# A change to a kernel

A Trainium2 kernel in Tile. Each change is traced through the code before it is run; then its result is given, and at the end why.

## The inputs

The reference program's inputs, by name, type and shape:

~~~text
x: float32 [64, 256, 320]
ctx_2048: float32 [64, 77, 512]
fside_S_0: float32 [256]
L0_xattn_Wq: float32 [320, 320]
L0_xattn_Wk: float32 [320, 512]
L0_xattn_Wv: float32 [320, 512]
L0_xattn_Wk_ip: float32 [320, 512]
L0_xattn_Wv_ip: float32 [320, 512]
L0_xattn_Wo: float32 [320, 320]
L0_xattn_bo: float32 [320]
L1_xattn_W_q: float32 [320, 320]
L1_xattn_W_k: float32 [512, 320]
L1_xattn_W_v: float32 [512, 320]
L1_xattn_W_k_ip: float32 [512, 320]
L1_xattn_W_v_ip: float32 [512, 320]
L1_xattn_W_out: float32 [320, 320]
L1_xattn_b_out: float32 [320]
~~~

## The kernel

This version passes the check below.

~~~python
from contextlib import ExitStack
import concourse.bass as bass
import concourse.tile as tile
from concourse import mybir
from concourse.masks import make_identity
from concourse._compat import with_exitstack
F32 = mybir.dt.float32
AF = mybir.ActivationFunctionType
ALU = mybir.AluOpType
AX = mybir.AxisListType
PSUM = bass.MemoryType.PSUM
H = 20
D = 16
C = 320
E = 512
S = 256
T = 77
NIP = 4
TT = T - NIP
P = 128
KE = E // P
PAD = 32
CP = H * PAD
HALF = 64
GV = T + D + 1
M = 64
GR = GV - M
R0, R1 = T - M, TT - M
QR = 32
SLOTS = H + 4
UNITS = (((0, 0), (0, 1), (1, 0), (1, 1), (2, 0)), ((2, 0), (0, 0), (0, 1), (1, 0), (1, 1)))
BU = len(UNITS[0])
PLACES = (16, 0, 24, 8, 32)
HT = H - 4
NU = 2 * BU
LAG = NU + 3
SCALE = D**-0.5
SEM = 0.5
EPS = 1e-12
def keep_order(tc, first):
    before = {}
    kept = {mybir.EngineType.PE, mybir.EngineType.Activation, mybir.EngineType.DVE, mybir.EngineType.Pool}
    for n, ins in enumerate(list(tc.nc.cur_bb.bb.instructions)):
        if ins.engine not in kept and not (ins.engine == mybir.EngineType.SP and n < first):
            continue
        if ins.engine in before:
            tc.add_manual_dep(
                ins, before[ins.engine].name,
                mybir.DependencyInfo(mybir.DependencyClass.NoSync, mybir.DependencyReason.DATA),
                reason="keep_order",
            )
        before[ins.engine] = ins
@with_exitstack
def tile_two_cross_attentions(ctx: ExitStack, tc: tile.TileContext, a: dict, out: bass.AP):
    nc = tc.nc
    x_in, c_in, cip_in = a["x"], a["ctx"], a["ctx_ip"]
    NB = x_in.shape[1] // S
    NP = NB // 2
    S2 = 2 * S
    const = ctx.enter_context(tc.tile_pool(name="const", bufs=1))
    big = ctx.enter_context(tc.tile_pool(name="big", bufs=2))
    sp = ctx.enter_context(tc.tile_pool(name="sp", bufs=2))
    small = ctx.enter_context(tc.tile_pool(name="small", bufs=4))
    psc = ctx.enter_context(tc.tile_pool(name="psc", bufs=1, space=PSUM))
    dram = ctx.enter_context(tc.tile_pool(name="dram", bufs=1, space=bass.MemoryType.DRAM))
    ptr = ctx.enter_context(tc.tile_pool(name="ptr", bufs=2, space=PSUM))
    pms = ctx.enter_context(tc.tile_pool(name="pms", bufs=2, space=PSUM))
    def load_chan(name, queue):
        w = const.tile([P, 4, C], F32, tag=name, name=name)
        nc.vector.memset(w[HALF:, 2, :], 0.0)
        nc.vector.memset(w[:HALF, 3, :], 0.0)
        queue.dma_start(w[:, :2, :], a[name][: 2 * P, :].rearrange("(i p) c -> p i c", p=P))
        for b in range(2):
            queue.dma_start(w[b * HALF : (b + 1) * HALF, 2 + b, :], a[name][2 * P :, :])
        return w
    def load_out(name, queue):
        w = const.tile([P, 4, C], F32, tag=name, name=name)
        nc.vector.memset(w[HALF:, 2, :], 0.0)
        nc.vector.memset(w[:HALF, 3, :], 0.0)
        rows = a[name].rearrange("(h d) c -> h d c", d=PAD)[:, :D, :]
        for i in range(2):
            queue.dma_start(w[:, i, :], rows[8 * i : 8 * i + 8])
        for b in range(2):
            queue.dma_start(w[b * HALF : (b + 1) * HALF, 2 + b, :], rows[HT:])
        return w
    def load_ctx_weight(name, queue, into=None):
        w = const.tile([P, KE, C], F32, tag=name, name=name) if into is None else into
        queue.dma_start(w, a[name].rearrange("(k p) c -> p k c", p=P))
        return w
    def load_bias(name, queue):
        w = const.tile([P, 3], F32, tag=name, name=name)
        queue.dma_start(w[:, :2], a[name][: 2 * P, :].rearrange("(i p) o -> p (i o)", p=P))
        for b in range(2):
            queue.dma_start(w[b * HALF : (b + 1) * HALF, 2:], a[name][2 * P :, :])
        return w
    cts, xts = {}, {}
    def load_context(p):
        ct = cts[p] = big.tile([P, KE, 2, T], F32, tag="ct", name=f"ct{p}", bufs=3)
        nc.sync.dma_start(
            ct.rearrange("p k b t -> p k (b t)"),
            c_in[:, 2 * p * T : 2 * (p + 1) * T].rearrange("(k p) t -> p k t", p=P),
        )
    def channels(tag, name, bufs):
        t = big.tile([P, 2 * S2 + S], F32, tag=tag, name=name, bufs=bufs)
        return t[:, : 2 * S2].rearrange("p (i t) -> p i t", i=2), t[:, 2 * S2 :]
    def load_x(p, queue=nc.sync):
        main, last = xts[p] = channels("x", f"x{p}", 4)
        t0 = p * S2
        queue.dma_start(main, x_in[: 2 * P, t0 : t0 + S2].rearrange("(i p) t -> p i t", p=P))
        for b in range(2):
            queue.dma_start(last[b * HALF : (b + 1) * HALF, :], x_in[2 * P :, t0 + b * S : t0 + (b + 1) * S])
    wv, wq, wo, bo = [None] * 2, [None] * 2, [None] * 2, [None] * 2
    cfs = {}
    def load_rows(i):
        r0 = i * P
        n = min(P, NB * T - r0)
        cf = cfs[i] = sp.tile([P, KE, P], F32, tag="cf", name=f"cf{i}")
        nc.sync.dma_start(cf[:, :, :n], c_in[:, r0 : r0 + n].rearrange("(k p) t -> p k t", p=P))
    def key_columns(l, c0, c1):
        return a[f"wk{l}"].rearrange("(k p) c -> p k c", p=P)[:, :, c0:c1]
    wk = [const.tile([P, KE, 2 * P], F32, tag=f"wk{l}", name=f"wk{l}") for l in range(2)]
    wk_last = const.tile([P, KE, P], F32, tag="wk_last", name="wk_last")
    nc.sync.dma_start(wk[0][:, :, :P], key_columns(0, 0, P))
    load_context(0)
    nc.sync.dma_start(wk[0][:, :, P:], key_columns(0, P, 2 * P))
    for l in range(2):
        nc.sync.dma_start(wk_last[:, :, l * HALF : (l + 1) * HALF], key_columns(l, 2 * P, C))
    wq[0] = load_chan("wq0", nc.scalar)
    load_x(0, nc.scalar)
    load_rows(0)
    wv[0], wv[1] = load_ctx_weight("wv0", nc.sync), load_ctx_weight("wv1", nc.sync)
    load_rows(1)
    nc.sync.dma_start(wk[1], key_columns(1, 0, 2 * P))
    wkip = big.tile([P, KE, C], F32, tag="x", name="wkip", bufs=4)
    wvip = big.tile([P, KE, C], F32, tag="x", name="wvip", bufs=4)
    cip = big.tile([P, 2 * S2 + S], F32, tag="aT1", name="cip", bufs=1)
    cip = cip[:, : KE * NIP * NB].rearrange("p (k t) -> p k t", k=KE)
    smask = const.tile([P, 2], F32, tag="smask", name="smask")
    def load_more(g):
        queue = nc.sync
        if g == 1:
            queue.dma_start(cip, cip_in.rearrange("(k p) t -> p k t", p=P))
            load_ctx_weight("wkip1", queue, wkip)
        elif g == 3:
            load_ctx_weight("wvip1", queue, wvip)
        elif g == 5:
            wo[0], bo[0] = load_out("wo0", queue), load_bias("bo0", queue)
        elif g == 6:
            wq[1] = load_chan("wq1", queue)
        elif g == 8:
            wo[1], bo[1] = load_out("wo1", queue), load_bias("bo1", queue)
            queue.dma_start(smask, a["smask"])
    ident = const.tile([P, P], F32, tag="ident", name="ident")
    make_identity(nc, ident)
    ones = const.tile([P, P], F32, tag="ones", name="ones")
    nc.vector.memset(ones, 1.0)
    def blocks(name, rows, n, width):
        m = const.tile([P, n], F32, tag=name, name=name)
        nc.gpsimd.memset(m, 1.0)
        nc.gpsimd.affine_select(
            out=m[:rows], in_=m[:rows], pattern=[[-width, n]], compare_op=ALU.is_ge,
            fill=0.0, base=0, channel_multiplier=1,
        )
        nc.gpsimd.affine_select(
            out=m[:rows], in_=m[:rows], pattern=[[width, n]], compare_op=ALU.is_ge,
            fill=0.0, base=width - 1, channel_multiplier=-1,
        )
        return m
    head_mask = blocks("head_mask", P, 8, D)
    for n in (4, 2):
        nc.gpsimd.tensor_add(head_mask[:, :n], head_mask[:, :n], head_mask[:, n : 2 * n])
    ip_mask = blocks("ip_mask", HT * NIP, HT, NIP)
    half = blocks("half", P, 2, M)
    rest0 = blocks("rest0", 8 * R0, 8, R0)
    rest1 = const.tile([P, 4, 2], F32, tag="rest1", name="rest1")
    nc.gpsimd.memset(rest1, 1.0)
    for sign in (1, -1):
        nc.gpsimd.affine_select(
            out=rest1, in_=rest1, pattern=[[-sign * QR, 4], [-sign * R1, 2]], compare_op=ALU.is_ge,
            fill=0.0, base=0 if sign > 0 else R1 - 1, channel_multiplier=sign,
        )
    for n in (2, 1):
        nc.gpsimd.tensor_add(rest1[:, :n], rest1[:, :n], rest1[:, n : 2 * n])
    rest1 = rest1[:, 0]
    gv = [const.tile([P, 3, 4, GV], F32, tag=f"gv{b}", name=f"gv{b}") for b in range(2)]
    gr = [const.tile([P, 3, 2, GR], F32, tag=f"gr{b}", name=f"gr{b}") for b in range(2)]
    for b in range(2):
        nc.vector.memset(gv[b][:, :, :, GV - 1 :], 1.0)
        nc.vector.memset(gr[b], 0.0)
        nc.gpsimd.tensor_copy(
            gr[b][:, :, :, GR - 1 :], rest1.unsqueeze(1).unsqueeze(3).broadcast_to([P, 3, 2, 1])
        )
    v_rest = [const.tile([P, C], F32, tag=f"v_rest{b}", name=f"v_rest{b}") for b in range(2)]
    g_rest = [const.tile([P, R0], F32, tag=f"g_rest{b}", name=f"g_rest{b}") for b in range(2)]
    for t in (*v_rest, *g_rest):
        nc.vector.memset(t, 0.0)
    parts1 = [const.tile([P, 5, 2, M], F32, tag=f"parts1{i}", name=f"parts1{i}") for i in range(3)]
    for t in parts1:
        nc.vector.memset(t[:, 4], 0.0)
    vip_rows = dram.tile([NIP * NB, C], F32, tag="vip_rows", name="vip_rows")
    v_rows = {}
    kipT = const.tile([P, 3, NIP * NB], F32, tag="kipT", name="kipT")
    rip = const.tile([P, NIP * NB], F32, tag="rip", name="rip")
    def image_keys(i):
        ps = pms.tile([P, 512], F32, tag="ms", name=f"kip_ps{i}")
        for k in range(KE):
            for r0, r1 in ((0, P),) if i < 2 else ((0, HALF), (HALF, P)):
                nc.tensor.matmul(
                    ps[r0:r1, : NIP * NB], wkip[:, k, i * P : min((i + 1) * P, C)], cip[:, k, :],
                    start=(k == 0), stop=(k == KE - 1),
                )
        nc.scalar.copy(kipT[:, i, :], ps[:, : NIP * NB])
    def image_rows():
        for r0 in range(0, NIP * NB, P):
            n = min(P, NIP * NB - r0)
            ps = pms.tile([P, 512], F32, tag="ms", name=f"vip_ps{r0}")
            for k in range(KE):
                nc.tensor.matmul(
                    ps[:n, :C], cip[:, k, r0 : r0 + n], wvip[:, k, :], start=(k == 0), stop=(k == KE - 1)
                )
            rows = small.tile([P, C], F32, tag="vm", name=f"vip_rows{r0}", bufs=1)
            nc.scalar.copy(rows[:n], ps[:n, :C])
            nc.sync.dma_start(vip_rows[r0 : r0 + n, :], rows[:n])
    def image_norms():
        sq = wkip.rearrange("p k c -> p (k c)")[:, : KE * NIP * NB].rearrange("p (k t) -> p k t", k=KE)
        nc.vector.tensor_mul(sq, cip, cip)
        ps = pms.tile([P, 512], F32, tag="ms", name="ss_ps")
        for k in range(KE):
            nc.tensor.matmul(ps[:, : NIP * NB], ones, sq[:, k, :], start=(k == 0), stop=(k == KE - 1))
        nc.vector.tensor_scalar_max(rip, ps[:, : NIP * NB], EPS * EPS)
        nc.scalar.activation(rip, rip, AF.Sqrt)
        nc.vector.reciprocal(rip, rip)
    kTs, kbds, qs, vips, aTs = {}, {}, {}, {}, {}
    def keys(l, p, i):
        nt = (T, TT)[l]
        if i == 0:
            kTs[l] = big.tile([P, 2, 2, T], F32, tag=f"kT{l}", name=f"kT{l}_{p}", bufs=1)
        ps = pms.tile([P, 512], F32, tag="ms", name=f"k_ps{l}_{p}_{i}")
        pv = ps[:, : 2 * nt].rearrange("p (b t) -> p b t", b=2)
        for k in range(KE):
            nc.tensor.matmul(
                pv, wk[l][:, k, i * P : (i + 1) * P], cts[p][:, k, :, :nt], start=(k == 0), stop=(k == KE - 1)
            )
        nc.scalar.copy(kTs[l][:, i, :, :nt], pv)
    def last_keys(p):
        ps = pms.tile([P, 512], F32, tag="ms", name=f"kl_ps{p}")
        pv = ps[:, : 2 * T].rearrange("p (b t) -> p b t", b=2)
        for k in range(KE):
            nc.tensor.matmul(pv, wk_last[:, k, :], cts[p][:, k], start=(k == 0), stop=(k == KE - 1))
        for l in range(2):
            nt = (T, TT)[l]
            kl = kls[l, p] = big.tile([P, 2, T], F32, tag=f"kl{l}", name=f"kl{l}_{p}", bufs=1 + l)
            own, other = (slice(h * HALF, (h + 1) * HALF) for h in (l, 1 - l))
            nc.scalar.copy(kl[own, :, :nt], pv[own, :, :nt])
            nc.sync.dma_start(kl[other, :, :nt], kl[own, :, :nt])
    kls = {}
    def place_image_keys(p):
        k = kipT[:, :, 2 * p * NIP : 2 * (p + 1) * NIP].rearrange("p i (b t) -> p i b t", b=2)
        nc.gpsimd.tensor_copy(kTs[1][:, :, :, TT:], k[:, :2])
        nc.gpsimd.tensor_copy(kls[1, p][:, :, TT:], k[:, 2])
    def keys_by_head(l, p, b):
        kbd = kbds[l, b] = big.tile([P, 3, 2, T], F32, tag=f"kbd{l}", name=f"kbd{l}_{p}_{b}")
        for i, k in ((slice(0, 2), kTs[l][:, :, b, :]), (slice(2, 3), kls[l, p][:, b : b + 1, :])):
            full = [P, k.shape[1], 2, T]
            nc.gpsimd.tensor_tensor(
                kbd[:, i], k.unsqueeze(2).broadcast_to(full),
                head_mask[:, :2].unsqueeze(1).unsqueeze(3).broadcast_to(full), ALU.mult,
            )
    stage = {}
    def value_rows(i, l):
        n = min(P, NB * T - i * P)
        if l == 0:
            stage[i] = sp.tile([P, 2, C], F32, tag="vs", name=f"vs{i}", bufs=1)
        ps = pms.tile([P, 512], F32, tag="ms", name=f"v_ps{l}_{i}")
        for k in range(KE):
            nc.tensor.matmul(ps[:n, :C], cfs[i][:, k, :n], wv[l][:, k, :], start=(k == 0), stop=(k == KE - 1))
        nc.scalar.copy(stage[i][:n, l, :], ps[:n, :C])
        if l:
            v_rows[i] = dram.tile([P, 2, C], F32, tag="v_rows", name=f"v_rows{i}", bufs=8)
            nc.sync.dma_start(v_rows[i][:n], stage[i][:n])
            if (i + 2) * P < NB * T:
                load_rows(i + 2)
    def from_rows(to, l, p, b, t0, t1):
        r0 = (2 * p + b) * T
        at, end = r0 + t0, r0 + t1
        while at < end:
            i, r = divmod(at, P)
            n = min(P - r, end - at)
            o = at - r0 - t0
            nc.sync.dma_start(to[o : o + n, :], v_rows[i][r : r + n, l, :])
            at += n
    v0s = {}
    fetched = {}
    def values(l, p, b):
        nt = (T, TT)[l]
        rem = nt - M
        vm = small.tile([P, C], F32, tag="vm", name=f"vm{l}_{p}_{b}", bufs=1)
        vr = v_rest[b] if l else small.tile([8 * rem, C], F32, tag="vr", name=f"vr{p}_{b}", bufs=1)
        for e in range(2):
            from_rows(vm[e * M : (e + 1) * M, :], l, p, b, 0, M)
        for i in range(8):
            r = i // 2 * QR + i % 2 * rem if l else i * rem
            from_rows(vr[r : r + rem, :], l, p, b, M, nt)
        fetched[l] = (vm, vr)
    def place_values(l, p, b):
        rem = (T, TT)[l] - M
        vm, vr = fetched[l]
        if l:
            for j in range(2):
                rows = slice(j * M, (j + 1) * M)
                for part in range(2):
                    nc.gpsimd.tensor_copy(
                        gv[b][rows, part, :, T : T + D].rearrange("p (e a) d -> p e a d", e=2),
                        vm[rows, 8 * D * part : 8 * D * (part + 1)].rearrange(
                            "p (a j e d) -> p j e a d", a=2, j=2, e=2
                        )[:, j],
                    )
                nc.gpsimd.tensor_copy(
                    gv[b][rows, 2, :, T : T + D].rearrange("p (e a) d -> p e a d", e=2),
                    vm[rows, HT * D + j * QR : HT * D + (j + 1) * QR]
                    .rearrange("p (e d) -> p e d", e=2).unsqueeze(2).broadcast_to([M, 2, 2, D]),
                )
            for r in range(4):
                rows = slice(r * QR, (r + 1) * QR)
                full = [QR, 2, 2, D]
                nc.gpsimd.tensor_tensor(
                    gr[b][rows, :2, :, T - M : T - M + D],
                    vr[rows, : HT * D].rearrange("p (i r e d) -> p r i e d", i=2, r=4, e=2)[:, r],
                    rest1[rows].unsqueeze(1).unsqueeze(3).broadcast_to(full), ALU.mult,
                )
                c0 = HT * D + r % 2 * QR
                nc.gpsimd.tensor_tensor(
                    gr[b][rows, 2, :, T - M : T - M + D], vr[rows, c0 : c0 + QR].rearrange("p (e d) -> p e d", e=2),
                    rest1[rows].unsqueeze(2).broadcast_to([QR, 2, D]), ALU.mult,
                )
            return
        v0, vr0 = v0s[b] = (
            small.tile([P, H // 2, 2, D], F32, tag="v0", name=f"v0_{p}_{b}", bufs=2),
            small.tile([8 * rem, SLOTS, D], F32, tag="vr0", name=f"vr0_{p}_{b}", bufs=2),
        )
        nc.gpsimd.tensor_tensor(
            v0, vm.rearrange("p (j e d) -> p j e d", e=2, d=D),
            half.unsqueeze(1).unsqueeze(3).broadcast_to([P, H // 2, 2, D]), ALU.mult,
        )
        n = 8 * rem
        v = vr[:n].rearrange("p (h d) -> p h d", d=D)
        nc.gpsimd.tensor_tensor(
            vr0[:, :16].rearrange("p (i g) d -> p i g d", g=8),
            v[:, :16].rearrange("p (i g) d -> p i g d", g=8),
            rest0[:n].unsqueeze(1).unsqueeze(3).broadcast_to([n, 2, 8, D]), ALU.mult,
        )
        nc.gpsimd.tensor_tensor(
            vr0[:, 16:].rearrange("p (i g) d -> p i g d", g=4),
            v[:, 16:].unsqueeze(1).broadcast_to([n, 2, 4, D]),
            rest0[:n].rearrange("p (i g) -> p i g", g=4).unsqueeze(3).broadcast_to([n, 2, 4, D]), ALU.mult,
        )
    def image_values(p, b):
        n, r0 = HT * NIP, (2 * p + b) * NIP
        vip = vips[p, b] = big.tile([n, 2 * P], F32, tag="vip", name=f"vip{p}_{b}", bufs=3)
        for h in range(HT):
            nc.sync.dma_start(vip[h * NIP : (h + 1) * NIP, :], vip_rows[r0 : r0 + NIP, : 2 * P])
    def place_image_values(p, b):
        n, vip = HT * NIP, vips[p, b]
        v = vip.rearrange("p (h d) -> p h d", d=D)
        nc.gpsimd.tensor_tensor(v, v, ip_mask[:n].unsqueeze(2).broadcast_to([n, HT, D]), ALU.mult)
    def last_image_values(p, b):
        r0 = (2 * p + b) * NIP
        v = vips[p, b, "last"] = small.tile([P, NIP, HALF], F32, tag="vlast", name=f"vlast{p}_{b}", bufs=1)
        nc.sync.dma_start(v, vip_rows[r0 : r0 + NIP, 2 * P :].unsqueeze(0).broadcast_to([P, NIP, HALF]))
    grams = {}
    def gram(p, b):
        ct = cts[p]
        ps = pms.tile([P, 512], F32, tag="ms", name=f"g_ps{p}_{b}")
        for k in range(KE):
            nc.tensor.matmul(ps[:TT, :T], ct[:, k, b, :TT], ct[:, k, b, :], start=(k == 0), stop=(k == KE - 1))
        r = rip[:TT, (2 * p + b) * NIP : (2 * p + b + 1) * NIP]
        g = small.tile([P, T], F32, tag="gram", name=f"gram{p}_{b}", bufs=2)
        rows = small.tile([TT, R0], F32, tag="gram_rest", name=f"gram_rest{p}_{b}", bufs=2)
        nc.scalar.copy(g[:M, :M], ps[:M, :M])
        nc.scalar.copy(rows, ps[:TT, M:T])
        nc.gpsimd.tensor_mul(rows[:, R1:], rows[:, R1:], r)
        nc.gpsimd.tensor_scalar_mul(g[:M, M:TT], rows[:M, :R1], 2.0)
        nc.gpsimd.tensor_copy(g[:M, TT:], rows[:M, R1:])
        nc.sync.dma_start(g[M:, :], g[:M, :])
        gx = g_rest[b]
        for i in range(8):
            r0 = i // 2 * QR + i % 2 * R1
            nc.sync.dma_start(gx[r0 : r0 + R1, :], rows[M:TT, :])
        grams[b] = g
    def place_gram(b):
        g, gx = grams[b], g_rest[b]
        nc.gpsimd.tensor_copy(
            gv[b][:, :, :, :T], g.unsqueeze(1).unsqueeze(1).broadcast_to([P, 3, 4, T])
        )
        full = [P, 3, 2, R0]
        nc.gpsimd.tensor_tensor(
            gr[b][:, :, :, :R0], gx.unsqueeze(1).unsqueeze(1).broadcast_to(full),
            rest1.unsqueeze(1).unsqueeze(3).broadcast_to(full), ALU.mult,
        )
    def halves(name, w, src):
        main, last = src
        ps = [pms.tile([P, 2, S], F32, tag="ms", name=f"{name}_{b}") for b in range(2)]
        for b in range(2):
            for k in range(2):
                for m in range(2):
                    nc.tensor.matmul(
                        ps[b][:, m, :], w[:, k, m * P : (m + 1) * P], main[:, k, b * S : (b + 1) * S],
                        start=(k == 0 and m == 0), stop=False,
                    )
        def rest():
            for m in range(2):
                for b in range(2):
                    rows = slice(b * HALF, (b + 1) * HALF)
                    nc.tensor.matmul(
                        ps[b][:, m, :], w[rows, 2 + b, m * P : (m + 1) * P], last[rows, :],
                        start=False, stop=(m == 1),
                    )
            return ps
        return rest
    held = {}
    def last_queries(l, p):
        main, last = xts[p]
        ps = pms.tile([P, 512], F32, tag="ms", name=f"q_ps{l}_{p}_2")
        to = [ps[s * HALF : (s + 1) * HALF, :S].rearrange("p (b t) -> p b t", b=2) for s in range(2)]
        for i in range(2):
            for s in range(2):
                nc.tensor.matmul(
                    to[s], wq[l][:, i, C - HALF :],
                    main[:, i, :].rearrange("p (b s t) -> p b s t", b=2, s=2)[:, :, s, :],
                    start=(i == 0), stop=False,
                )
        def rest():
            for b in range(2):
                for s in range(2):
                    nc.tensor.matmul(
                        to[s][:, b, :], wq[l][:, 2 + b, C - HALF :], last[:, s * P : (s + 1) * P],
                        start=False, stop=(b == 1),
                    )
            q = qs[l, p, 2] = big.tile([P, 2, P], F32, tag=f"q{l}2", name=f"q{l}_{p}_2", bufs=1)
            nc.scalar.copy(q.rearrange("p b t -> p (b t)"), ps[:, :S])
        return rest
    def queries(l, p):
        rest = halves(f"q_ps{l}_{p}", wq[l], xts[p])
        def end():
            ps = rest()
            q = big.tile([P, 2, S2], F32, tag=f"q{l}", name=f"q{l}_{p}", bufs=2 - l)
            for m in range(2):
                qs[l, p, m] = q[:, m, :]
            return [lambda b=b: nc.scalar.copy(q[:, :, b * S : (b + 1) * S], ps[b]) for b in range(2)]
        held["q"] = end
    def project(l, p):
        rest = halves(f"o_ps{l}_{p}", wo[l], aTs[l, p])
        def end():
            ps = rest()
            def out_of(m):
                to = xts[p][0][:, m, :]
                for b in range(2):
                    t = to[:, b * S : (b + 1) * S]
                    nc.vector.scalar_tensor_tensor(t, ps[b][:, m, :], bo[l][:, m : m + 1], t, ALU.add, ALU.add)
                if l:
                    nc.sync.dma_start(out[m * P : (m + 1) * P, p * S2 : (p + 1) * S2], to)
            return [lambda m=m: out_of(m) for m in range(2)]
        held["o"] = end
    def project_last(l, p):
        (main, last), to = aTs[l, p], xts[p][1]
        ps = pms.tile([P, 512], F32, tag="ms", name=f"o_ps{l}_{p}_2")[:, :S]
        c0, t0 = 2 * P, p * S2
        for k in range(3):
            for b in range(2):
                nc.tensor.matmul(
                    ps[b * HALF : (b + 1) * HALF, :], wo[l][:, k + b * (k == 2), c0:],
                    main[:, k, b * S : (b + 1) * S] if k < 2 else last, start=(k == 0), stop=(k == 2),
                )
        nc.vector.scalar_tensor_tensor(to, ps, bo[l][:, 2:], to, ALU.add, ALU.add)
        if l:
            for b in range(2):
                nc.sync.dma_start(out[c0:, t0 + b * S : t0 + (b + 1) * S], to[b * HALF : (b + 1) * HALF, :])
    stats = {}
    ws, pts = {}, {}
    def eight(t, u):
        return t[:, PLACES[u] : PLACES[u] + 8].rearrange("p (r e) ... -> p r e ...", e=2)
    SEM0 = 4 * T
    def scores(ps, start, stop, l, p, b, u):
        part, s = UNITS[l][u]
        q, kbd, t0 = qs[l, p, part], kbds[l, b], b * S + s * P
        for r in range(4):
            rows = slice(r * QR, (r + 1) * QR)
            nc.tensor.matmul(
                ps[:, r, 2 * T * l : 2 * T * (l + 1)], q[rows, b, :] if part == 2 else q[rows, t0 : t0 + P],
                kbd[rows, part].rearrange("p e t -> p (e t)"), start=start, stop=stop,
            )
    def shifted(ps, l, p, b, u):
        nt = (T, TT)[l]
        name = f"{l}_{p}_{b}{u}"
        if l and u == 0:
            stats[p, b] = (
                small.tile([P, 2 * H, NIP], F32, tag="att", name=f"att{p}_{b}", bufs=3),
                big.tile([P, 2 * H, NIP + D + 1], F32, tag="sums", name=f"sums{p}_{b}", bufs=3),
                small.tile([P, 2 * H], F32, tag="nrm", name=f"nrm{p}_{b}", bufs=3),
            )
        sc = ps[:, :, 2 * T * l : 2 * T * (l + 1)].rearrange("p r (e t) -> p r e t", t=T)
        mx = small.tile([P, 4, 2], F32, tag="mx", name=f"mx{name}")
        nc.vector.tensor_reduce(mx, sc[:, :, :, :nt], AX.X, ALU.max)
        w = ws[l] = sp.tile([P, 4, 2, T], F32, tag=f"w{l}", name=f"w{name}", bufs=2 - l)
        nc.vector.tensor_tensor(
            w, sc, mx.unsqueeze(3).broadcast_to([P, 4, 2, T]), ALU.subtract
        )
    def exponential(l, g, p, b, u):
        w = ws[l]
        if not l:
            nc.scalar.activation(w, w, AF.Exp, scale=SCALE)
            return
        two = ws[l] = parts1[g % 3]
        nc.scalar.activation(two[:, :4].rearrange("p (e a) j t -> p (a j) e t", e=2), w[:, :, :, :M], AF.Exp, scale=SCALE)
        nc.scalar.activation(
            rests(two), w[:, :, :, M:TT], AF.Exp, scale=SCALE
        )
        nc.gpsimd.tensor_copy(eight(stats[p, b][0], u), w[:, :, :, TT:])
    def rests(two):
        r = two[:, 4].rearrange("p j (a c) -> p (j a) c", c=QR)
        return r[:, :, : 2 * R1].rearrange("p r (e t) -> p r e t", e=2)
    def normalize(g):
        w = ws[0]
        sm = small.tile([P, 4, 2], F32, tag="sm", name=f"sm{g}")
        nc.vector.tensor_reduce(sm, w, AX.X, ALU.add)
        nc.vector.reciprocal(sm, sm)
        two = ws[0] = sp.tile([P, 8 * T], F32, tag="parts0", name=f"parts0_{g}")
        w, sm = (t.rearrange("p j g ... -> p (j g) ...") for t in (w, sm))
        for t0, t1 in ((0, M), (M, T)):
            nc.gpsimd.tensor_tensor(
                two[:, 8 * t0 : 8 * t1].rearrange("p (h t) -> p h t", h=8), w[:, :, t0:t1],
                sm.unsqueeze(2).broadcast_to([P, 8, t1 - t0]), ALU.mult,
            )
    def transposed(l, p, b, u, w):
        n = P if l else 8 * R0
        part, s = UNITS[l][u]
        flat = w.rearrange("p i j t -> p (i j t)") if l else w
        ps = ptr.tile([P, 4, P], F32, tag="tr", name=f"tr{l}_{p}_{b}{u}")
        pr = ptr.tile([P, 4, P], F32, tag="tr", name=f"rtr{l}_{p}_{b}{u}")
        for i in range(4):
            nc.tensor.transpose(ps[:, i, :], flat[:, i * P : (i + 1) * P], ident)
        nc.tensor.transpose(pr[:n, 0, :], flat[:, 4 * P : 4 * P + n], ident)
        if l:
            pts[1] = (
                sp.tile([P, 4, P], F32, tag="pt1", name=f"pt1_{p}_{b}_{u}"),
                sp.tile([n, P], F32, tag="pr1", name=f"pr1_{p}_{b}_{u}"),
            )
            nc.scalar.copy(pts[1][0], ps)
            nc.scalar.copy(pts[1][1], pr[:n, 0, :])
            return
        if part == 2:
            pt, rt = pts[0, 2, b] = (
                sp.tile([P, 2, S], F32, tag="pt2", name=f"pt2_{p}_{b}"),
                sp.tile([n, P], F32, tag="pr2", name=f"pr2_{p}_{b}"),
            )
            nc.scalar.copy(
                pt.rearrange("p l (s t) -> p s l t", s=2), ps.rearrange("p (s l) t -> p s l t", s=2)
            )
            nc.scalar.copy(rt, pr[:n, 0, :])
            return
        if s == 0:
            pts[0, part] = (
                sp.tile([P, 4, S], F32, tag="pt0", name=f"pt0_{p}_{b}_{part}"),
                sp.tile([n, S], F32, tag="pr0", name=f"pr0_{p}_{b}_{part}"),
            )
        pt, rt = pts[0, part]
        nc.scalar.copy(pt[:, :, s * P : (s + 1) * P], ps)
        nc.scalar.copy(rt[:, s * P : (s + 1) * P], pr[:n, 0, :])
    def keep_busy(n, pool=ptr, tag="tr"):
        if n:
            ps = pool.tile([P, 4, P], F32, tag=tag, name=f"busy{len(busy)}")
            busy.append(n)
            for i in range(n):
                nc.tensor.transpose(ps[:, i % 4, :], ident, ident)
    busy = []
    def semantics(ps, start, stop, p, b, u, rows):
        part, _ = UNITS[1][u]
        pt, rt = rows
        for i in range(4):
            for j in range(2):
                half_rows = slice(j * M, (j + 1) * M)
                at = SEM0 + i // 2 * GV
                nc.tensor.matmul(
                    ps[:, i % 2 * 2 + j, at : at + GV], pt[half_rows, i, :], gv[b][half_rows, part, i, :],
                    start=start and i < 2, stop=False,
                )
        for r in range(4):
            quarter = slice(r * QR, (r + 1) * QR)
            nc.tensor.matmul(
                ps[:, r, SEM0 : SEM0 + 2 * GV].rearrange("p (e d) -> p e d", d=GV)[:, :, M:],
                rt[quarter, :], gr[b][quarter, part], start=False, stop=stop,
            )
    def by_block(ps):
        return ps[:, :, SEM0 : SEM0 + 2 * GV].rearrange("p r (e t) -> p r e t", t=GV)
    def weighted(ps, p, b, u, w):
        sm = by_block(ps)
        prod = sp.tile([P, 4, 2, TT], F32, tag="prod", name=f"prod{p}_{b}{u}", bufs=1)
        nc.vector.tensor_tensor(
            prod[:, :, :, :M], sm[:, :, :, :M], w[:, :4].rearrange("p (e a) j t -> p (a j) e t", e=2), ALU.mult
        )
        nc.vector.tensor_tensor(prod[:, :, :, M:], sm[:, :, :, M:TT], rests(w), ALU.mult)
        return prod
    def attend(p, b, part):
        if (0, p) not in aTs:
            aTs[0, p] = channels("aT0", f"aT0_{p}", 1)
        main, last = aTs[0, p]
        pool, tag = (pms, "ms") if b or part else (ptr, "tr")
        ps = pool.tile([P, 2, S], F32, tag=tag, name=f"pv{p}_{b}_{part}")
        both = b == 1 and part == 1
        def heads(to, b, pair, pt, start):
            nc.tensor.matmul(
                to, v0s[b][0][:, pair].rearrange("p e d -> p (e d)"), pt, start=start, stop=False
            )
        def rest(to, b, slot, rt, stop):
            nc.tensor.matmul(
                to, v0s[b][1][:, slot : slot + 2].rearrange("p e d -> p (e d)"), rt, start=False, stop=stop
            )
        rows = [slice(j * PAD, (j + 1) * PAD) for j in range(4)]
        pt, rt = pts[0, part]
        for j in range(4):
            heads(ps[rows[j], 0, :], b, 4 * part + j, pt[:, j, :], True)
        for j in range(4):
            rest(ps[rows[j], 0, :], b, 2 * (4 * part + j), rt, not both)
        if both:
            for j in range(4):
                heads(ps[rows[j], 1, :], j // 2, 8 + j % 2, pts[0, 2, j // 2][0][:, j % 2, :], False)
            for s in range(2):
                for j in range(4):
                    rest(
                        ps[rows[j], 1, s * P : (s + 1) * P], j // 2, HT + 4 * s + 2 * (j % 2),
                        pts[0, 2, j // 2][1], s == 1,
                    )
        nc.scalar.copy(main[:, part, b * S : (b + 1) * S], ps[:, 0, :])
        if both:
            nc.scalar.copy(last, ps[:, 1, :])
    lasts = {}
    def text_output(p, b):
        sums = stats[p, b][1]
        rec = small.tile([P, 2 * H], F32, tag="rec", name=f"rec{p}_{b}", bufs=2)
        nc.vector.reciprocal(rec, sums[:, :, NIP + D])
        an = big.tile([P, 2, HT, D], F32, tag="an", name=f"an{p}_{b}", bufs=1)
        if b == 0:
            lasts[p] = big.tile([P, 2, 2, H - HT, D], F32, tag="an_last", name=f"an_last{p}", bufs=1)
        by_head(an, lasts[p][:, :, b], sums[:, :, NIP : NIP + D], rec)
        return an
    def text_transposed(p, b):
        an = made["an"]
        if b == 0:
            aTs[1, p] = channels("aT1", f"aT1_{p}", 1)
        main = aTs[1, p][0]
        for s in range(2):
            ps = ptr.tile([P, 4, P], F32, tag="tr", name=f"atr{p}_{b}{s}")
            t = an[:, s].rearrange("p h d -> p (h d)")
            for i in range(2):
                nc.tensor.transpose(ps[:, i, :], t[:, i * P : (i + 1) * P], ident)
            t0 = b * S + s * P
            nc.scalar.copy(main[:, :, t0 : t0 + P], ps[:, :2])
    def last_image_outputs(p, b):
        v = vips[p, b, "last"].rearrange("p t (h d) -> p t h d", d=D)
        w, to = weights[p, b, "last"], lasts[p][:, :, b]
        part = [P, 2, H - HT, D]
        for t in range(NIP):
            prod = small.tile(part, F32, tag="ip_last", name=f"ip_last{p}_{b}{t}", bufs=1)
            nc.gpsimd.tensor_tensor(
                prod, v[:, t].unsqueeze(1).broadcast_to(part), w[:, :, :, t].unsqueeze(3).broadcast_to(part), ALU.mult
            )
            nc.gpsimd.tensor_add(to, to, prod)
    def last_transposed(p):
        ps = pms.tile([P, 512], F32, tag="ms", name=f"ltr{p}")
        for s in range(2):
            nc.tensor.transpose(
                ps[:, s * P : (s + 1) * P], lasts[p][:, s].rearrange("p b h d -> p (b h d)"), ident
            )
        nc.scalar.copy(aTs[1, p][1], ps[:, :S])
    one = const.tile([P, 1], F32, tag="one", name="one")
    def by_head(to, last, t, factor):
        n = t.shape[2]
        for out, at in ((to[:, 0], 0), (last, HT), (to[:, 1], H + 4)):
            m = H - HT if out is last else HT
            full = [P, 2, m, n] if out is last else [P, m, n]
            k = 2 * m if out is last else m
            x, f = t[:, at : at + k], factor[:, at : at + k]
            if out is last:
                x = x.rearrange("p (s h) d -> p s h d", s=2)
                f = f.rearrange("p (s h) -> p s h", s=2)
            nc.gpsimd.tensor_tensor(out, x, f.unsqueeze(len(full) - 1).broadcast_to(full), ALU.mult)
    nums = {}
    full = [P, 2 * H, NIP]
    least = {}
    def image_least(p, b):
        total = stats[p, b][1][:, :, NIP + D]
        t = least[p, b] = small.tile([P, 2 * H], F32, tag="least", name=f"least{p}_{b}", bufs=1)
        nc.gpsimd.tensor_mul(t, total, total)
    def image_squares(p, b):
        r = stats[p, b][2]
        nc.vector.scalar_tensor_tensor(r, least[p, b], EPS * EPS, r, ALU.mult, ALU.max)
    def image_norm(p, b):
        r = stats[p, b][2]
        nc.scalar.activation(r, r, AF.Sqrt, scale=(SCALE / SEM) ** 2)
        nc.scalar.activation(one, r[:, :1], AF.Exp, scale=0.0)
    def image_scores(p, b):
        att, sums, r = stats[p, b]
        num = nums[p, b] = small.tile(full, F32, tag="num", name=f"num{p}_{b}", bufs=2)
        nc.vector.reciprocal(r, r)
        nc.gpsimd.tensor_mul(num, sums[:, :, :NIP], r.unsqueeze(2).broadcast_to(full))
        nc.gpsimd.tensor_add(num, num, att)
    def image_shifted(p, b):
        num = nums[p, b]
        most = small.tile([P, 2 * H], F32, tag="most", name=f"most{p}_{b}", bufs=1)
        nc.vector.tensor_reduce(most, num, AX.X, ALU.max)
        nc.gpsimd.tensor_sub(num, num, most.unsqueeze(2).broadcast_to(full))
    def image_exponential(p, b):
        nc.scalar.activation(nums[p, b], nums[p, b], AF.Exp, scale=SCALE)
    def image_weights(p, b):
        num = nums[p, b]
        m = small.tile([P, 2, H], F32, tag="imx", name=f"imx{p}_{b}", bufs=1)
        r = m.rearrange("p s h -> p (s h)")
        nc.vector.tensor_reduce(r, num, AX.X, ALU.add)
        nc.vector.reciprocal(r, r)
        nc.gpsimd.tensor_mul(m, m, smask.unsqueeze(2).broadcast_to([P, 2, H]))
        to = weights[p, b] = small.tile([P, 2, HT, NIP], F32, tag="iw", name=f"iw{p}_{b}", bufs=2)
        last = weights[p, b, "last"] = small.tile(
            [P, 2, H - HT, NIP], F32, tag="iw_last", name=f"iw_last{p}_{b}", bufs=1
        )
        by_head(to, last, num, r)
    weights = {}
    def image_transposed(p):
        n = HT * NIP
        ps = ptr.tile([P, 4, P], F32, tag="tr", name=f"itr{p}")
        for b in range(2):
            w = weights[p, b].rearrange("p s h t -> p s (h t)")
            for s in range(2):
                nc.tensor.transpose(ps[:n, 2 * b + s, :], w[:, s], ident)
        wT = big.tile([n, S2], F32, tag="iwT", name=f"iwT{p}", bufs=1)
        nc.scalar.copy(wT, ps[:n].rearrange("p j t -> p (j t)"))
        return wT
    def image_attend(p):
        wT = made["wT"]
        both = [pms.tile([P, 512], F32, tag="ms", name=f"ipv{p}_{i}") for i in range(2)]
        for b in range(2):
            for i in range(2):
                rows = slice(i * QR, (i + 1) * QR)
                nc.tensor.matmul(
                    both[i][:, b * S : (b + 1) * S], vips[p, b][rows, i * P : (i + 1) * P],
                    wT[rows, b * S : (b + 1) * S], start=True, stop=True,
                )
        def out_of(i):
            main = aTs[1, p][0]
            if p == NP - 1:
                nc.vector.tensor_add(main[:, i, :], both[i], main[:, i, :])
                return
            nc.scalar.copy(t[:, i, :], both[i])
            if i:
                nc.gpsimd.tensor_add(main, t, main)
        t = big.tile([P, 2, S2], F32, tag="ip_out", name=f"ip_out{p}", bufs=1)
        return [lambda i=i: out_of(i) for i in range(2)]
    made = {}
    def fillers(k, p):
        f = ([], [], [], [])
        def add(half, q, fn, *args):
            if 0 <= q < NP:
                f[half].append((fn, args))
        if k == 0:
            if p == 0:
                for l in range(2):
                    add(0, p, value_rows, 0, l)
                add(1, p, values, 0, p, 0)
            add(0, p - 1, gram, p - 1, 0)
            add(0, p - 3, project_last, 1, p - 3)
            add(2, p - 2, text_transposed, p - 2, 0)
            if p:
                add(2, p, place_values, 0, p, 0)
            add(2, p - 1, values, 1, p - 1, 0)
        elif k == 1:
            if p == 0:
                for l in range(2):
                    add(l, p, value_rows, 1, l)
                add(1, p, place_values, 0, p, 0)
            add(0, p - 1, project, 0, p - 1)
            add(1, p - 2, last_image_values, p - 2, 0)
            add(1, p - 1, place_gram, 0)
            add(1, p, keys_by_head, 0, p, 1)
            add(1, p - 1, keys_by_head, 1, p - 1, 0)
        elif k == 2:
            if p == 0:
                for i in range(2):
                    add(0, p, keys, 1, p, i)
            add(0, p - 1, project_last, 0, p - 1)
            add(1, p + 1, load_x, p + 1)
            add(1, p - 1, lambda: made.update(q=last_queries(1, p - 1)))
            add(2, p - 1, lambda: made["q"]())
            add(1, p - 1, place_values, 1, p - 1, 0)
            add(1, p, values, 0, p, 1)
        elif k == 3:
            add(0, p + 1, load_context, p + 1)
            add(0, p, lambda: last_queries(0, p)())
            if p == 0:
                add(1, p, image_keys, 0)
            add(1, p - 1, queries, 1, p - 1)
            add(1, p, place_values, 0, p, 1)
            add(1, p - 1, keys_by_head, 1, p - 1, 1)
        elif k == 4:
            if p == 0:
                add(0, p, image_keys, 1)
            else:
                add(0, p, keys, 1, p, 0)
            add(1, p - 1, values, 1, p - 1, 1)
            add(1, p - 2, last_image_outputs, p - 2, 0)
            add(1, p + 1, queries, 0, p + 1)
        elif k == 5:
            if p == 0:
                add(0, p, image_keys, 2)
            add(0, p + 1, keys, 0, p + 1, 0)
            add(1, p - 1, gram, p - 1, 1)
            add(2, p - 2, text_transposed, p - 2, 1)
            add(1, p - 2, last_image_values, p - 2, 1)
        elif k == 6:
            while len(made_rows) * P < min(NB, 2 * (p + 2)) * T:
                rows_todo.extend((len(made_rows), l) for l in range(2))
                made_rows.append(rows_todo[-1])
            for n in range(len(rows_todo) // 2):
                add(0, p, value_rows, *rows_todo.pop(0))
            if p == 0:
                add(0, p, image_norms)
            else:
                add(1, p, keys, 1, p, 1)
            add(1, p, place_image_keys, p)
        elif k == 7:
            add(0, p + 1, keys, 0, p + 1, 1)
            add(1, p + 1, last_keys, p + 1)
            add(1, p - 2, lambda: made.update(wT=image_transposed(p - 2)))
            add(1, p - 2, last_image_outputs, p - 2, 1)
            add(1, p - 1, image_values, p - 1, 0)
            if p == 0:
                add(1, p, image_rows)
        elif k == 8:
            while rows_todo:
                add(0, p, value_rows, *rows_todo.pop(0))
            add(1, p - 1, place_gram, 1)
            add(1, p + 1, keys_by_head, 0, p + 1, 0)
            add(1, p - 1, image_values, p - 1, 1)
            add(1, p - 1, place_values, 1, p - 1, 1)
            add(1, p - 2, last_transposed, p - 2)
            add(3, p - 2, lambda: held.update(i=lambda: image_attend(p - 2)))
        else:
            add(0, p - 2, project, 1, p - 2)
            add(1, p + 1, values, 0, p + 1, 0)
            for b in range(2):
                add(1, p - 1, place_image_values, p - 1, b)
        return f
    rows_todo, made_rows = [], [0, 1]
    def unit(g):
        return (g // NU, g % NU // BU, g % BU) if 0 <= g < NP * NU else None
    for i in range(2):
        keys(0, 0, i)
    last_keys(0)
    keys_by_head(0, 0, 0)
    queries(0, 0)
    for fn in held.pop("q")():
        fn()
    def sums_out(ps):
        nc.scalar.copy(eight(stats[before1[:2]][1], before1[2]), by_block(ps)[:, :, :, TT:])
        if ends:
            image_least(*before1[:2])
    last0 = last1 = before1 = None
    later, early, middle = {}, {}, {}
    for g in range(NP * NU + LAG + 12):
        p, k = divmod(g, NU)
        first, second, third, begin = fillers(k, p)
        if g == NU + 3:
            in_order = len(nc.cur_bb.bb.instructions)
        load_more(g)
        now = [unit(g), unit(g - LAG)]
        ps = prod = None
        for fn, args in early.pop(g, ()):
            fn(*args)
        drains = [fn for what in ("q", "o") if what in held for fn in held.pop(what)()]
        for fn in drains:
            fn()
        drains = []
        if now[0] or now[1] or before1:
            ps = psc.tile([P, 4, 512], F32, tag="sc", name=f"sc{g}")
            todo = []
            if before1:
                todo.append((semantics, (*before1[:3], before1[4])))
            for l in range(2):
                if now[l]:
                    todo.append((scores, (l, *now[l])))
            for n, (fn, args) in enumerate(todo):
                fn(ps, n == 0, n == len(todo) - 1, *args)
        for fn, args in begin:
            fn(*args)
        if "i" in held:
            drains += held.pop("i")()
        for fn in drains:
            fn()
        ends = before1 and before1[2] == BU - 1
        for l in range(2):
            if now[l]:
                shifted(ps, l, *now[l])
        if g in middle:
            fn, args = middle.pop(g)
            fn(*args)
        new1 = None
        if last1:
            transposed(1, *last1)
            new1 = (*last1, pts[1])
        if now[0] and k != 5:
            exponential(0, g, *now[0])
        if k == 2:
            for fn, args in first:
                fn(*args)
        if before1:
            prod = weighted(ps, *before1[:4])
        if g - NP * NU in (18, 19):
            keep_busy(6)
        if k != 2:
            for fn, args in first:
                fn(*args)
        if before1 and k in (1, 6, 8):
            sums_out(ps)
        if last0:
            transposed(0, *last0)
        idle = g - NP * NU
        if idle > 2:
            keep_busy(14 if now[1] else {13: 12, 14: 16, 15: 14, 16: 16, 17: 16}.get(idle, 0))
        if idle == 17:
            fn, args = second.pop(0)
            fn(*args)
            keep_busy(8)
        if now[0] and k == 5:
            exponential(0, g, *now[0])
        if before1 and k not in (1, 6, 8):
            sums_out(ps)
        if now[1]:
            exponential(1, g, *now[1])
        if now[0]:
            normalize(g)
        for fn, args in later.pop(g, ()):
            fn(*args)
        if before1:
            q, b, u = before1[:3]
            nc.vector.tensor_reduce(eight(stats[q, b][2], u), prod, AX.X, ALU.add)
            if ends:
                image_squares(q, b)
                made["an"] = text_output(q, b)
                later[g + 1] = [(image_scores, (q, b))]
                middle[g + 2] = (image_shifted, (q, b))
                later[g + 2] = [(image_exponential, (q, b))]
                early[g + 3] = [(image_weights, (q, b))]
        for fn, args in second:
            fn(*args)
        if last0:
            q, b, u, _ = last0
            if u == 1 or u == BU - 1:
                attend(q, b, int(u > 1))
        for fn, args in third:
            fn(*args)
        if g in (6, 7, 9, 10, 18, 19) or -6 <= idle <= -2:
            keep_busy(8, pms, "ms")
        if ends:
            image_norm(*before1[:2])
        last0 = (*now[0], ws[0]) if now[0] else None
        before1 = new1
        last1 = (*now[1], ws[1]) if now[1] else None
    keep_order(tc, in_order)
def kernel(**inputs):
    import numpy as np
    import concourse.bacc as bacc
    from concourse.bass_utils import run_bass_kernel_spmd
    given = {k: np.asarray(v) for k, v in inputs.items()}
    nb = given["x"].shape[0]
    ctx_rows = given["ctx_2048"].reshape(nb * T, E)
    ip_rows = given["ctx_2048"][:, TT:, :].reshape(nb * NIP, E)
    def padded(w):
        rows = np.zeros((H, PAD, C), w.dtype)
        rows[:, :D] = w.reshape(H, D, C)
        return rows.reshape(CP, C)
    laid = {
        "x": given["x"].reshape(nb * S, C).T,
        "ctx": ctx_rows.T,
        "ctx_ip": ip_rows.T,
        "smask": given["fside_S_0"].reshape(S // P, P).T,
        "wq0": given["L0_xattn_Wq"].T,
        "wk0": given["L0_xattn_Wk"].T,
        "wv0": given["L0_xattn_Wv"].T,
        "wo0": padded(given["L0_xattn_Wo"].T),
        "bo0": given["L0_xattn_bo"].reshape(C, 1),
        "wq1": given["L1_xattn_W_q"],
        "wk1": given["L1_xattn_W_k"],
        "wv1": given["L1_xattn_W_v"],
        "wkip1": given["L1_xattn_W_k_ip"],
        "wvip1": given["L1_xattn_W_v_ip"],
        "wo1": padded(given["L1_xattn_W_out"]),
        "bo1": given["L1_xattn_b_out"].reshape(C, 1),
    }
    nc = bacc.Bacc("TRN2", target_bir_lowering=False, num_devices=1)
    arrays, aps = {}, {}
    for name, v in laid.items():
        v = np.ascontiguousarray(v)
        arrays[f"in_{name}_dram"] = v
        aps[name] = nc.dram_tensor(
            f"in_{name}_dram", v.shape, mybir.dt.from_np(v.dtype), kind="ExternalInput"
        ).ap()
    out = nc.dram_tensor("out_0_dram", (C, nb * S), F32, kind="ExternalOutput").ap()
    with tile.TileContext(nc) as tc:
        tile_two_cross_attentions(tc, aps, out)
    r = run_bass_kernel_spmd(nc, [arrays], core_ids=[0])
    got = r.results[0]["out_0_dram"]
    return np.ascontiguousarray(got.T).reshape(nb, S, C)
~~~

## The check

Each version is built for the chip and then run in the instruction-level simulator with its race detector on. The run must end, and the outputs must be finite and agree with the reference within bounds. A version can fail by a data race, a semaphore race, a deadlock, NaN or inf, wrong values, a read of memory that it has not written, or a refusal by the build. The simulator fills memory that was never written with NaN and refuses most reads of bytes that still belong to an earlier tile. Tile gives a tile its slot at its first write; tiles of one tag take their slots in the order in which the code first writes them, while other ready work may be reordered; a deadlock over slots is found when the kernel is built. The race detector takes semaphore waits and drains, with what follows from them, as order. Queue order serves between TensorE's matmuls and transposes, except in the row-tile case below; on another engine it does not order a compute instruction's write after an earlier compute instruction's read, whatever the distance. It also counts as data races, when nothing orders them, two engines on one PSUM bank and 32-partition quadrant, reads included; two matmuls from different row tiles of one tiling mode into one bank and quadrant; and two Pool instructions in which different Q7 cores both read or both write the same 16 partitions, the cores being counted from each operand's start partition. A wait on an engine's compute instruction covers its earlier compute instructions. Most reads of SBUF or PSUM bytes last written under another tensor's name are refused, padding included.

## Change 1, to the kernel above

~~~diff
--- before.py
+++ after.py
@@ -799,13 +799,16 @@
             add(1, p - 1, queries, 1, p - 1)
             add(1, p, place_values, 0, p, 1)
             add(1, p - 1, keys_by_head, 1, p - 1, 1)
+            if p - 2 == NP - 1:
+                add(1, p - 2, last_image_outputs, p - 2, 0)
         elif k == 4:
             if p == 0:
                 add(0, p, image_keys, 1)
             else:
                 add(0, p, keys, 1, p, 0)
             add(1, p - 1, values, 1, p - 1, 1)
-            add(1, p - 2, last_image_outputs, p - 2, 0)
+            if p - 2 < NP - 1:
+                add(1, p - 2, last_image_outputs, p - 2, 0)
             add(1, p + 1, queries, 0, p + 1)
         elif k == 5:
             if p == 0:
@@ -840,10 +843,13 @@
             add(1, p + 1, keys_by_head, 0, p + 1, 0)
             add(1, p - 1, image_values, p - 1, 1)
             add(1, p - 1, place_values, 1, p - 1, 1)
-            add(1, p - 2, last_transposed, p - 2)
+            if p - 2 < NP - 1:
+                add(1, p - 2, last_transposed, p - 2)
             add(3, p - 2, lambda: held.update(i=lambda: image_attend(p - 2)))
         else:
             add(0, p - 2, project, 1, p - 2)
+            if p - 2 == NP - 1:
+                add(1, p - 2, last_transposed, p - 2)
             add(1, p + 1, values, 0, p + 1, 0)
             for b in range(2):
                 add(1, p - 1, place_image_values, p - 1, b)
@@ -912,8 +918,6 @@
                 fn(*args)
         if before1:
             prod = weighted(ps, *before1[:4])
-        if g - NP * NU in (18, 19):
-            keep_busy(6)
         if k != 2:
             for fn, args in first:
                 fn(*args)
~~~

### Trace

1. The hunks, in order.
 - k==3 gains `add(1, p - 2, last_image_outputs, p - 2, 0)` when `p - 2 == NP - 1`. It touches `ip_last`, `an_last`, `vlast` and `iw_last` on Pool.
 - k==4 keeps that call only for `p - 2 < NP - 1`.
 - k==8 keeps `last_transposed` only for earlier pairs.
 - The k==9 branch gains `last_transposed` for the last pair, in list `second`. It touches PSUM tag "ms" (pool `pms`, bufs=2) and `aTs[1, p][1]`.
 - `keep_busy(6)` at idle 18 and 19 goes. It took a `ptr` tile, tag "tr".

2. Numbers. NU = 10, BU = 5 and LAG = 13. With idle = g − NP·NU, the loop ends at idle 24. `p - 2 == NP - 1` means p = NP+1, so idle 10 to 19, where k = idle − 10. The move of `last_image_outputs` is idle 14 to 13; the move of `last_transposed` is idle 18 to 19.

3. Is everything for `last_image_outputs(NP-1, 0)` written by idle 13? Layer 1, b=0 of the last pair takes units at idle 3 to 7, and `before1` lags by two, so `ends` holds at idle 9. `text_output` there makes `lasts[p]` and writes its b=0 part. `early[g + 3]` runs `image_weights` at idle 12, which writes `weights[p, b, "last"]`. `last_image_values(p-2, 0)` is issued at k=1, idle 11. All three writes precede idle 13 in the code.

4. Do the one-slot tags suffer from the move? `vlast` for b=1 is first written at idle 15 and `iw_last` for b=1 at idle 17, both still after the b=0 reader. The b=1 part of `an_last` is written at idle 14 by `text_output`, in columns other than `lasts[p][:, :, 0]`. At idle 13 the other k=3 additions have q = NP, NP+1 or NP+2 and are dropped by `if 0 <= q < NP`. Nothing is displaced.

5. Does the pop at idle 17 still take the intended function? k=7 is unedited: `second` begins with the `image_transposed` lambda, and `fn, args = second.pop(0)` takes it. Removing `keep_busy(6)` drops only transposes of `ident` into a tile that no one reads, so no data goes missing.

6. Does `last_transposed` at idle 19 still come before its readers? Its copy `nc.scalar.copy(aTs[1, p][1], ps[:, :S])` is read by `rest()` of `project`, popped from `held` as "o" at idle 20, and by `project_last(1, p - 3)` at idle 20. In code order the write is ahead of both. Its input, `lasts[p]`, is complete after `last_image_outputs(p-2, 1)` at idle 17. The data order is right.

7. Are PSUM slots free for it at idle 19? The order in k=9 is: `first` runs `project(1, NP-1)`, whose `halves` allocates `ps = [pms.tile([P, 2, S], F32, tag="ms", ...) for b in range(2)]` and writes both with the `main` matmuls. Both slots of "ms" are then held by o_ps b=0 and b=1. Their remaining accessors are the `rest()` matmuls and the `scalar_tensor_tensor` in `out_of`, all at idle 20. After that, still at idle 19, `second` runs `last_transposed`, whose `ps = pms.tile([P, 512], F32, tag="ms", name=f"ltr{p}")` is a third "ms" tile. Its first write is the transpose of `lasts[p]`.

8. Could `ltr` be given a slot anyway? It must await the release of o_ps b=0, which needs `rest()`. Those matmuls have `last[rows, :]` as moving operand, and `last` is `aTs[1, p][1]`, whose writer is the copy out of `ltr`. So `ltr` waits for o_ps, o_ps for `rest()`, `rest()` for the copy, and the copy for `ltr`. The cycle is one of data and slots; reordering other ready work cannot break it, since first writes of a tag keep code order. `keep_order` on the PE adds the same direction.

9. Did the earlier placement escape this? At idle 18, `image_attend` takes two "ms" tiles in `begin` and both are drained at once by `out_of`, so `ltr` there found a slot coming free without depending on itself. Earlier pairs keep k==8, so only the last pair is caught; it exists for any NP ≥ 1, and idle 19 is always reached.

10. Weighing. The Pool move and the dropped fillers close cleanly. The third "ms" tile between `project` and its held `rest()` is certain on every schedule, and such a slot cycle is found when the kernel is built. The forecast is a deadlock over the two `pms` slots.

Verdict before the run: it deadlocks (chance of passing: 3 in 100).

### Result

The version deadlocked.

~~~text
DeadlockException: Deadlock detected!
Tile ltr31_38932 (needed by I-38933, InstMatmult from kernel.py::671) is waiting for a slot of tag 'ms' of pool 'pms' (bufs=2); all of that tag's slots are held by o_ps1_31_0_38922, o_ps1_31_1_38923.
If the tiles on a line above must be live at the same time, raise bufs= for their tag or give some of them another tag.
  line 1010, in kernel: with tile.TileContext(nc) as tc:
~~~

## Trying a fix

Steps 7 and 8 found this fault: `ltr31` is the third tile of tag "ms", and `o_ps1_31_0` and `o_ps1_31_1` hold both slots (bufs=2). The repair must finish `last_transposed` before `project` takes slots; heading list `first` keeps it at idle 19.

~~~diff
--- before.py
+++ after.py
@@ -848,7 +848,7 @@
             add(3, p - 2, lambda: held.update(i=lambda: image_attend(p - 2)))
         else:
+            if p - 2 == NP - 1:
+                add(0, p - 2, last_transposed, p - 2)
             add(0, p - 2, project, 1, p - 2)
-            if p - 2 == NP - 1:
-                add(1, p - 2, last_transposed, p - 2)
             add(1, p + 1, values, 0, p + 1, 0)
             for b in range(2):
~~~

`ltr31` now follows the two `image_attend` tiles, which `out_of` drains at idle 18. One projection tile takes the other slot and the second waits only for the copy out of `ltr31`, which needs nothing from `project`. Two slots suffice, and `rest()` at idle 20 finds `last` written. No tile is added. What remains is a hidden ordering fault from the earlier `last_image_outputs` or the dropped fillers; steps 3 to 5 make that unlikely. Chance of passing: 93 in 100.

The patched version passed the check.

The pass confirms that `last_transposed` can stay at idle 19 once it is ahead of `project`; it does not test the dropped `keep_busy(6)` alone, and the patched version was not run on a chip. The patch cures the fault. It gives up letting the `main` matmuls of `project` run ahead of the transposes. The `begin` list of k==9 would be another place, not tried here. The repair did not have to finish `last_transposed` before `project` takes any slot: it is enough that `ltr31` takes its slot before the second `o_ps` tile does.

## Why change 1 failed

The rule is Tile's: a slot is reused only after the last access to its holder, and first writes of a tag keep the code's order. Before the change, `last_transposed` ran a trip ahead of `project`. Its copy therefore waited for neither `o_ps` tile, and `rest()` had its operand. The patch restores that order within the later trip.

On a chip. The build stops while the instructions are being ordered, so no program exists and nothing reaches a chip.

The trace in hindsight. Steps 7 and 8 decided it: the third "ms" tile, then the dependence of `rest()` on the copy out of `ltr`. The message's index 31 is the last pair, as step 9 said. The patched version keeps the moved `last_image_outputs` and the dropped `keep_busy(6)`, and it passed, which agrees with steps 3 to 5 but tests neither hunk alone.

To carry over. When a call that takes a tile is moved between the opening matmuls of a held group and its closing ones, count the tag's live slots there and ask whether the closing ones need the moved call's result or are kept behind it in their queue, as `keep_order` keeps them here.
